# A change to a kernel

A Trainium2 kernel in raw Bass. Each change is traced through the code before it is run; then its result is given, and at the end why.

## The inputs

From the reference program:

~~~python
kernel_name = 'mk_decoder_postln_d2_seqx_r4_91c077'
~~~

The reference program's inputs, by name, type and shape:

~~~text
x: float32 [8, 256, 512]
ctx_2048: float32 [8, 256, 512]
mask_BxSxS2_ff0: float32 [8, 256, 256]
L0_attn_Wq: float32 [512, 2048]
L0_attn_Wk: float32 [512, 1024]
L0_attn_Wv: float32 [512, 1024]
L0_attn_Wg: float32 [512, 8]
L0_attn_Wc: float32 [2048, 512]
L0_attn_bc: float32 [512]
L0_ffn_w_router: float32 [512, 128]
L0_ffn_w_gate: float32 [512, 2048]
L0_ffn_w_up: float32 [512, 2048]
L0_ffn_w_down: float32 [256, 512]
L0_ffn_amplitudes: float32 [128, 8, 2]
L0_ffn_expert_scale: float32 [128]
L0_ffn_shared_w_gate: float32 [512, 512]
L0_ffn_shared_w_up: float32 [512, 512]
L0_ffn_shared_w_down: float32 [512, 512]
L1_attn_Wq: float32 [512, 512]
L1_attn_Wk: float32 [128, 512]
L1_attn_Wv: float32 [128, 512]
L1_attn_memory: float32 [128, 128]
L1_attn_memory_norm: float32 [128, 1]
L1_attn_memory_weight: float32 [1]
L1_xattn_wq: float32 [512, 512]
L1_xattn_bq: float32 [512]
L1_xattn_wk: float32 [512, 512]
L1_xattn_bk: float32 [512]
L1_xattn_wv: float32 [512, 512]
L1_xattn_bv: float32 [512]
L1_xattn_wo: float32 [512, 512]
L1_xattn_bo: float32 [512]
L1_ffn_router_w: float32 [8, 512]
L1_ffn_down_w: float32 [8, 16, 512]
L1_ffn_up_w: float32 [8, 512, 16]
~~~

## The kernel

This version passes the check below. Parts that the changes do not touch are left out, as marked.

~~~python
from contextlib import ExitStack
import numpy as np
import concourse.bass as bass
from concourse import mybir
F32 = mybir.dt.float32
F32R = mybir.dt.float32r
BF16 = mybir.dt.bfloat16
I32 = mybir.dt.int32
ALU = mybir.AluOpType
ACTF = mybir.ActivationFunctionType
AX = mybir.AxisListType
NT = 16
NP = 4
KC = 4
# ... lines 15 to 18 left out
        self.sem, self.base, self.by = sem, base, by
    def upto(self, n):
        return self.sem, self.base + n * self.by
class Steps:
    def __init__(self, e, sem):
        self.e, self.sem, self.n = e, sem, 0
# ... lines 25 to 28 left out
class Rooms:
    def __init__(self):
        self.age, self.left, self.held, self.now, self.of = list(range(-8, 0)), [()] * 8, [False] * 8, 0, {}
    def take(self, key, n=1, pack=False):
        starts = [s for s in range(0, 8, n) if not any(self.held[s:s + n])]
        b = min(starts, key=lambda s: (pack and n == 1 and not self.held[s ^ 1], max(self.age[s:s + n])))
        self.of[key] = b, tuple(dict.fromkeys(t for i in range(b, b + n) for t in self.left[i]))
        self.held[b:b + n] = [True] * n
        return b
    def give(self, key, n, *left):
        b = self.of[key][0]
        self.now += 1
        for i in range(b, b + n):
            self.held[i], self.left[i], self.age[i] = False, left, self.now
    def use(self, key, n, *left, pack=False):
        self.take(key, n, pack)
        self.give(key, n, *left)
    def __getitem__(self, key):
        return self.of[key]
class Kit:
    def __init__(self, nc, ctx, d, out):
        self.nc, self.ctx, self.d, self.out = nc, ctx, d, out
        self.sems, self.told, self.rooms = {}, {}, Rooms()
        self.PS = ctx.enter_context(nc.psum_tensor("PS", [128, 8, 512], F32))
        T = lambda name, shape, dt=F32: ctx.enter_context(nc.sbuf_tensor(name, shape, dt))
        self.xN = T("xN", [128, NT, 512])
        self.idF, self.onesF = T("idF", [128, 128]), T("onesF", [128, 128])
# ... lines 56 to 61 left out
        self.consts = self.flag("pool_consts", 1)
# ... lines 63 to 66 left out
    def flag(self, name, n, by=1):
        f = Flag(self.sem(name), self.told.get(name, 0), by)
        self.told[name] = f.base + n * by
        return f
    def dma(self, name, n=1):
        return self.flag(name, n, 16)
    def tensors(self, stack):
        return lambda name, shape, dt=F32: stack.enter_context(self.nc.sbuf_tensor(name, shape, dt))
    def steps(self, e, name):
# ... lines 76 to 78 left out
class Norm:
    def __init__(self, K, tiles, by_act, *after):
        self.K, self.tiles, self.by_act, self.after = K, list(tiles), by_act, after
# ... lines 82 to 88 left out
        K.normed = self.done.upto(n)
    def stats(self, e, step):
        K = self.K
# ... lines 92 to 95 left out
        for i, t in enumerate(self.tiles):
            for w in self.came[i]:
                e.wait_ge(*w)
            e.bn_stats(K.st[:, i, :], K.xN[:, t, :]).then_inc(step.sem, 1)
# ... lines 100 to 108 left out
        K, n = self.K, len(self.tiles)
# ... lines 110 to 112 left out
    def newton(self, e, step, rounds=2):
        K, n = self.K, len(self.tiles)
        for _ in range(rounds):
# ... lines 116 to 118 left out
            step(e.scalar_tensor_tensor(out=K.ny[:, 0:n], in0=K.nb[:, 0:n], scalar=1.5, in1=K.ny[:, 0:n],
                                        op0=ALU.add, op1=ALU.mult))
    def apply_dve(self, e):
        K = self.K
        for i, t in enumerate(self.tiles):
            e.tensor_scalar(K.xN[:, t, :], K.xN[:, t, :], K.mv[:, i, 0:1], K.ny[:, i:i + 1], ALU.subtract,
                            ALU.mult).then_inc(self.done.sem, 1)
    def hand_over(self, e):
        K, n = self.K, len(self.tiles)
        e.scalar_tensor_tensor(out=K.nc_[:, 0:n], in0=K.mv[:, 0:n, 0], scalar=-1.0, in1=K.ny[:, 0:n],
                               op0=ALU.mult, op1=ALU.mult).then_inc(self.ready.sem, 1)
    def all_dve(self, e, step):
        self.stats(e, step)
        self.seed(e, step)
        self.newton(e, step)
        if self.by_act:
            self.hand_over(e)
        else:
            self.apply_dve(e)
    def apply_act(self, e):
        K = self.K
        e.wait_ge(*self.ready.upto(1))
        for i, t in enumerate(self.tiles):
            e.activation(K.xN[:, t, :], K.xN[:, t, :], ACTF.Identity, bias=K.nc_[:, i:i + 1],
                         scale=K.ny[:, i:i + 1]).then_inc(self.done.sem, 1)
def pair3(hi, lo):
    return ((hi[0], hi[1]), (hi[0], lo[1]), (lo[0], hi[1]))
def constants(K):
    def gpsimd(e):
        step = K.steps(e, "pool_step")
        e.memset(K.onesF[:, :], 1.0)
        e.memset(K.onesel[:, :, :], 0.0)
        step(e.memset(K.idF[:, :], 0.0))
        step(e.affine_select(out=K.idF[:, :], in_=K.idF[:, :], compare_op=ALU.not_equal, fill=1.0, base=0,
                             pattern=[[-1, 128]], channel_multiplier=1))
        e.tensor_copy(K.idB[:, :], K.idF[:, :])
        for i in range(4):
            last = e.memset(K.onesel[:, i, i:i + 1], 1.0)
        last.then_inc(K.consts.sem, 1)
    nothing = lambda e: None
    return nothing, nothing, nothing, gpsimd, nothing
def attention0(K):
    nc, d, PS, xN, idF = K.nc, K.d, K.PS, K.xN, K.idF
    N = 8 * NP
    steps = [(g, p) for g in range(8) for p in range(NP)]
# ... lines 164 to 172 stand in the diff
        A = W("A", [128, 2, 3, 128])
        E = W("E", [128, 2, 384])
        sq = W("sq", [128, 2, 384])
        aT = W("aT", [128, 2, 2, 384])
# ... lines 177 to 201 stand in the diff
    v_mm, v_act, v_dve = K.flag("pe_values", 4 * NT), K.flag("act_values", 2 * NT), K.flag("dve_values", 2 * NT)
    y_mm, y_out = K.flag("pe_attended", 2 * N), K.flag("dve_attended", 2 * N)
# ... lines 204 to 213 stand in the diff
                R.use(("qk", n, m), 1, k_out.upto(n + 1) if m == 1 else q_out.upto(2 * n + 1 + m // 2))
            for j in (0, 1):
                R.use(("gate", n, j), 1, e_exp.upto(2 * n + j + 1))
        if 2 <= n:
            for i in range(4):
                R.use(("out", n - 2, i), 1, o_add.upto(4 * (n - 2) + i + 1))
        if 1 <= n <= N:
            for j in (0, 1):
# ... lines 222 to 228 stand in the diff
            for j in (0, 1):
                R.use(("s", n, j), 2, s_sq.upto(2 * n + j + 1))
        if 1 <= n <= N:
            for h in (0, 1):
                R.use(("t", n - 1, h), 1, t_lo.upto(2 * (n - 1) + h + 1))
    rooms = dict(R.of)
    for t in range(NT):
# ... lines 236 to 261 stand in the diff
                b, left = rooms["qk", n, m]
                for w in left:
# ... lines 264 to 270 stand in the diff
                                      start=kc == 0 and i == 0, stop=kc == KC - 1 and i == 2)
                mm.then_inc(qk_mm.sem, 1)
# ... lines 273 to 286 left out
        def out(n):
            g, p = steps[n]
            for i in range(4):
# ... lines 290 to 297 left out
                for h in (0, 1):
                    for k, (y, w) in enumerate(pair3((yH, CH), (yL, CL))):
# ... lines 300 to 302 left out
        def attend(n):
            g, p = steps[n]
            for j in (0, 1):
# ... lines 306 to 308 left out
                if j == 0 and p == 0:
                    e.wait_ge(*v_act.upto(8 * (g // 2) + 8))
                    e.wait_ge(*v_dve.upto(8 * (g // 2) + 8))
                e.wait_ge(*s_at.upto(2 * n + j + 1))
                t0 = 4 * p + 2 * j
                v0, v1 = V[:, t0, g % 2, 0:129], V[:, t0 + 1, g % 2, 0:129]
                for h in (0, 1):
                    e.matmul(PS[:, b, 130 * h:130 * h + 129], aT[:, j, h, 0:128], v0, start=True, stop=True,
                             skip_group_check=True)
                for h in (0, 1):
                    e.matmul(PS[:, b + 1, 130 * h:130 * h + 129], aT[:, j, h, 128:256], v0, start=True, stop=False,
                             skip_group_check=True)
                    mm = e.matmul(PS[:, b + 1, 130 * h:130 * h + 129], aT[:, j, h, 256:384], v1, start=False,
# ... lines 322 to 337 stand in the diff
            for j in (0, 1):
                b, left = rooms["s", n, j]
# ... lines 340 to 350 left out
        def turn(n):
            for h in (0, 1):
# ... lines 353 to 355 left out
                for i in range(4):
                    j, tt = i // 2, i % 2
                    if h == 0 and tt == 0:
# ... lines 359 to 364 stand in the diff
            if 2 <= n:
                out(n - 2)
            if 1 <= n <= N:
# ... lines 368 to 396 stand in the diff
                b = rooms["qk", n, m][0]
                if m == 0 and n:
# ... lines 399 to 405 left out
                e.wait_ge(*e_mm.upto(2 * n + j + 1))
                e.activation(E[:, j, :], PS[:, b, 0:384], ACTF.Exp).then_inc(e_exp.sem, 1)
# ... lines 408 to 432 stand in the diff
                    e.activation(CH[:, :, :], gC[:, :, :], ACTF.Copy).then_inc(c_hi.sem, 1)
# ... lines 434 to 440 stand in the diff
                        e.wait_ge(*s_at.upto(2 * n + j))
                    e.wait_ge(*s_mm.upto(2 * n + j + 1))
                    e.activation(sq[:, :, :], PS[:, b:b + 2, 0:384], ACTF.Square, scale=SC).then_inc(s_sq.sem, 1)
            if 1 <= n <= N:
                for h in (0, 1):
                    b = rooms["t", n - 1, h][0]
                    if n > 1:
# ... lines 448 to 483 stand in the diff
                e.wait_ge(*(o_add.upto(4 * (n - 4) + i + 1) if n >= 4 else residual.upto(t + 1)))
                e.wait_ge(*o_mm.upto(4 * n + i + 1))
                e.tensor_tensor(xN[:, t, :], PS[:, b, :], xN[:, t, :], ALU.add).then_inc(o_add.sem, 1)
        def attended(n):
            for j in (0, 1):
# ... lines 489 to 491 left out
                e.wait_ge(*y_mm.upto(2 * n + j + 1))
                y = PS[:, b:b + 2, 0:260].rearrange("p a (h c) -> p a h c", h=2)
                step(e.tensor_scalar(nr[:, :, :, :], y[:, :, :, 128:129], 1e-6, None, ALU.add))
# ... lines 495 to 497 left out
        for n in range(N + 2):
            if n < N:
                if n:
                    e.wait_ge(*s_mm.upto(2 * n))
                e.wait_ge(*qk_mm.upto(3 * n + 2))
# ... lines 503 to 523 stand in the diff
                    e.wait_ge(*s_sq.upto(2 * n + j + 1))
                    e.wait_ge(*e_in.upto(2 * n + j + 1))
                    e.tensor_tensor(aT[:, j, :, :], sq[:, :, :], E[:, j:j + 1, :].broadcast_to([128, 2, 384]),
                                    ALU.mult).then_inc(s_at.sem, 1)
            if 1 <= n <= N:
                for h in (0, 1):
                    b = rooms["t", n - 1, h][0]
                    if n > 1:
                        e.wait_ge(*o_mm.upto(4 * (n - 1)))
# ... lines 533 to 538 stand in the diff
        e.memset(UT[:, :], 1.0)
# ... lines 540 to 543 left out
                        pattern=[[1, 128]], channel_multiplier=-1)
# ... lines 545 to 557 stand in the diff
                for j in (0, 1):
# ... lines 559 to 561 left out
                    e.tensor_scalar(A[:, j, 0, :], MSK[:, :], lg[:, c0:c0 + 1], None, ALU.mult)
                    e.tensor_scalar(A[:, j, 1, :], K.onesF[:, :], lg[:, c1:c1 + 1], None, ALU.mult)
                    e.tensor_scalar(A[:, j, 2, :], MSK[:, :], lg[:, c1:c1 + 1], None, ALU.mult).then_inc(a_in.sem, 1)
# ... lines 565 to 568 left out
                if p == NP - 1 and g + 1 < 8:
                    e.wait_ge(*in_qk.upto(g + 2))
                    e.wait_ge(*qk_hi.upto(g + 2))
                    e.tensor_tensor(QKL[:, :, :], gQK[:, :, :], QKH[:, :, :].bitcast(F32),
                                    ALU.subtract).then_inc(qk_lo.sem, 1)
            if n < NP:
# ... lines 575 to 577 left out
                for i in range(4 * n, 4 * n + 4):
                    e.tensor_tensor(xN[:, i, :], xN[:, i, :], bc[:, :], ALU.add).then_inc(residual.sem, 1)
            if 2 <= n:
                g2, p2 = steps[n - 2]
                if p2 == NP - 1 and g2 + 1 < 8:
                    e.wait_ge(*in_c.upto(g2 + 2))
                    e.wait_ge(*c_hi.upto(g2 + 2))
                    e.tensor_tensor(CL[:, :, :], gC[:, :, :], CH[:, :, :].bitcast(F32),
                                    ALU.subtract).then_inc(c_lo.sem, 1)
# ... lines 587 to 606 stand in the diff
            if n < N:
# ... lines 608 to 616 stand in the diff
                if p2 == NP - 1 and g2 + 1 < 8:
                    e.wait_ge(*c_hi.upto(g2 + 1))
                    e.wait_ge(*c_lo.upto(g2 + 1))
                    e.dma_start(gC[:, :, :], d["Wc"][g2 + 1]).then_inc(in_c.sem, 16)
            if n < N:
# ... lines 622 to 629 stand in the diff
    nc, d, PS, xN, idF = K.nc, K.d, K.PS, K.xN, K.idF
    J, U = 8, 2
    ends, came = K.ends, list(K.tx)
    SC = 32.0 ** -0.5
    with ExitStack() as ph:
        W = K.tensors(ph)
# ... lines 636 to 640 left out
        V = [W(f"cV{i}", [128, 2, 512]) for i in range(3)]
# ... lines 642 to 652 left out
    for j in range(J):
# ... lines 654 to 658 left out
        for i in range(8):
            if U == 2 or i % 2 == 0:
                put(base + i - 1, 0, "scores", j, i // (U // 2))
            put(base + i, 1, "soft", j, i)
# ... lines 663 to 674 left out
    in_c, in_v = [K.dma("dma_x%d" % y, 4) for y in (0, 1)], [K.dma("dma_ctx_v%d" % z, 3 - z // 2) for z in range(3)]
# ... lines 676 to 685 left out
    R = K.rooms = Rooms()
    R.take("scores", 4)
    norms = {}
# ... lines 689 to 708 left out
    norms[7] = Norm(K, range(12, 16), True)
    rooms = dict(R.of)
    K.rooms = Rooms()
    spans = ((0, 128), (128, 384))
    def tensor(e):
        for w in ends:
            e.wait_ge(*w)
        e.wait_ge(*K.consts.upto(1))
        for what, j, i in plan:
# ... lines 718 to 752 left out
            elif what == "pv":
# ... lines 754 to 758 left out
                e.wait_ge(*in_v[j % 3].upto(j // 3 + 1))
# ... lines 760 to 816 left out
        step = K.steps(e, "dve_step")
# ... lines 818 to 874 left out
    def gpsimd(e):
        for w in ends:
            e.wait_ge(*w)
        step = K.steps(e, "pool_step")
# ... lines 879 to 883 left out
        for what, j, i in plan:
            y = j % 2
            if what == "context":
                if j >= 2:
                    e.wait_ge(*s_in.upto(16 // U * (j - 1)))
                e.wait_ge(*in_c[y].upto(j // 2 + 1))
                e.tensor_copy(KH[y][:, :, :], cst[y][:, :, :]).then_inc(k_hi.sem, 1)
                e.wait_ge(*k_hi.upto(j + 1))
                e.tensor_tensor(KL[y][:, :, :], cst[y][:, :, :], KH[y][:, :, :].bitcast(F32),
                                ALU.subtract).then_inc(k_lo.sem, 1)
            elif what == "quotient":
# ... lines 895 to 897 left out
                e.tensor_tensor(xN[:, 2 * j + i, :], oN[:, i, :], xN[:, 2 * j + i, :], ALU.add).then_inc(added.sem, 1)
    def sync(e):
        for w in ends:
            e.wait_ge(*w)
        for j in (0, 1):
            e.dma_start(cst[j][:, :, :], d["cT"][:, :, 256 * j:256 * j + 256]).then_inc(in_c[j].sem, 16)
            e.dma_start(V[j][:, :, :], d["c"][:, 2 * j:2 * j + 2, :]).then_inc(in_v[j].sem, 16)
        for j in range(2, J):
            e.wait_ge(*k_lo.upto(j - 1))
            e.dma_start(cst[j % 2][:, :, :], d["cT"][:, :, 256 * j:256 * j + 256]).then_inc(in_c[j % 2].sem, 16)
            if j >= 3:
                e.wait_ge(*a_mm.upto(4 * j - 8))
            e.dma_start(V[j % 3][:, :, :], d["c"][:, 2 * j:2 * j + 2, :]).then_inc(in_v[j % 3].sem, 16)
    K.ends = (n_mm.upto(2 * J), a_out.upto(4 * J), n_out.upto(2 * J), added.upto(2 * J), n_rec.upto(J))
    return tensor, scalar, vector, gpsimd, sync
def experts0(K):
    nc, d, PS, xN, idF = K.nc, K.d, K.PS, K.xN, K.idF
    ends, came = K.ends, list(K.tx)
    with ExitStack() as ph:
        W = K.tensors(ph)
        XH, XL = W("bXH", [128, KC, 2048], F32R), W("bXL", [128, KC, 2048], F32R)
# ... lines 919 to 948 left out
    x_mm, x_hi, x_lo = K.flag("pe_turned", 16), K.flag("act_x_hi", 16), K.flag("dve_x_lo", 16)
# ... lines 950 to 960 left out
    R = K.rooms
# ... lines 962 to 982 left out
        K.tx[t] = (o_add.upto(t + 1),)
    rooms = dict(R.of)
    K.rooms = Rooms()
    norms = [Norm(K, range(4 * p, 4 * p + 4), True) for p in range(NP)]
    def tensor(e):
        for w in ends:
            e.wait_ge(*w)
        def tile(n):
# ... lines 991 to 997 left out
            if k == 0 and t % 4 == 0:
                e.wait_ge(*x_lo.upto(t + 4))
# ... lines 1000 to 1004 left out
        for what, p in seq:
# ... lines 1006 to 1017 left out
            elif what == "route":
# ... lines 1019 to 1023 left out
                e.wait_ge(*x_lo.upto(4 * p + 4))
# ... lines 1025 to 1096 left out
    def scalar(e):
# ... lines 1098 to 1114 left out
        for what, p in seq:
            if what == "turn":
                for kc in range(KC):
                    e.wait_ge(*x_mm.upto(4 * p + kc + 1))
                    e.activation(XH[:, kc, 512 * p:512 * p + 512], PS[:, rooms["turn", p, kc][0], :],
                                 ACTF.Copy).then_inc(x_hi.sem, 1)
# ... lines 1121 to 1163 left out
    def vector(e):
        for w in ends:
            e.wait_ge(*w)
        step = K.steps(e, "dve_step")
# ... lines 1168 to 1175 left out
        e.tensor_tensor(rL, sg[1][:, :, 0:128], rH.bitcast(F32), ALU.subtract).then_inc(r_lo.sem, 1)
# ... lines 1177 to 1187 left out
        for what, p in seq:
            if what == "turn":
                for kc in range(KC):
                    c = slice(512 * p, 512 * p + 512)
                    e.wait_ge(*x_hi.upto(4 * p + kc + 1))
                    e.tensor_tensor(XL[:, kc, c], PS[:, rooms["turn", p, kc][0], :], XH[:, kc, c].bitcast(F32),
                                    ALU.subtract).then_inc(x_lo.sem, 1)
            elif what == "choose":
# ... lines 1196 to 1201 left out
                e.tensor_tensor(pq[:, :, :], lgt, rm[:, :, :].broadcast_to([128, 4, 128]),
                                ALU.subtract).then_inc(c_in.sem, 1)
# ... lines 1204 to 1239 left out
        for t in range(NT):
# ... lines 1241 to 1244 left out
            e.tensor_tensor(tL[:, 0:2, :], PS[:, b, 0:256].rearrange("p (a c) -> p a c", a=2),
                            tH[:, 0:2, :].bitcast(F32), ALU.subtract).then_inc(u_lo.sem, 1)
            e.wait_ge(*u_hi.upto(2 * t + 2))
            e.tensor_tensor(tL[:, 2:6, :], PS[:, b + 1, :].rearrange("p (a c) -> p a c", a=4),
                            tH[:, 2:6, :].bitcast(F32), ALU.subtract).then_inc(u_lo.sem, 1)
# ... lines 1250 to 1254 left out
            e.tensor_tensor(xN[:, t, :], PS[:, rooms["out", t][0], :], xN[:, t, :], ALU.add).then_inc(o_add.sem, 1)
            if t % 4 == 3:
                norms[t // 4].all_dve(e, step)
    def gpsimd(e):
        for w in ends:
            e.wait_ge(*w)
        def split_w(k):
            e.wait_ge(*w_hi.upto(k + 1))
            e.tensor_tensor(WL[k % 2][:, :, :], sg[k % 2][:, :, :], WH[k % 2][:, :, :].bitcast(F32),
                            ALU.subtract).then_inc(w_lo.sem, 1)
# ... lines 1265 to 1267 left out
        for k in range(1, 8):
            if k <= 3:
                e.wait_ge(*d_hi.upto(k))
                e.tensor_tensor(DL[:, 2 * k - 2:2 * k, :], sg[k % 2][:, 0:2, :],
                                DH[:, 2 * k - 2:2 * k, :].bitcast(F32), ALU.subtract).then_inc(d_lo.sem, 1)
# ... lines 1273 to 1300 left out
    K.ends = (o_mm.upto(NT), u_hi.upto(2 * NT), o_add.upto(NT), t_add.upto(7 * NT), w_lo.upto(10))
    return tensor, scalar, vector, gpsimd, sync
def attention1(K):
    nc, d, PS, xN, idF = K.nc, K.d, K.PS, K.xN, K.idF
    J, B = 16, 8
    ends, came = K.ends, list(K.tx)
    with ExitStack() as ph:
        W = K.tensors(ph)
        WH, WL = W("aWH", [128, KC, 768], F32R), W("aWL", [128, KC, 768], F32R)
        PT = W("aPT", [128, 8, 2, 512])
        XH = [W(f"aXH{i}", [128, KC, 256], F32R) for i in range(2)]
        XL = [W(f"aXL{i}", [128, KC, 256], F32R) for i in range(2)]
# ... lines 1313 to 1319 left out
        V = [W(f"aV{i}", [128, 2, 8, 32]) for i in range(3)]
# ... lines 1321 to 1353 left out
    x_mm, x_hi, x_lo = K.flag("pe_turned", B), K.flag("act_x_hi", B), K.flag("dve_x_lo", B)
    k_mm, k_hi, k_lo = K.flag("pe_keys", B), K.flag("act_k_hi", B), K.flag("dve_k_lo", B)
    u_mm, v_in = K.flag("pe_project", B), K.flag("dve_values", B)
    v_mm, v_out = K.flag("pe_values", B), K.flag("act_values", B)
# ... lines 1358 to 1369 left out
    R = K.rooms
    norms = {}
# ... lines 1372 to 1402 left out
    norms[15] = Norm(K, (14, 15), True)
    rooms = dict(R.of)
    K.rooms = Rooms()
# ... lines 1406 to 1528 left out
    def scalar(e):
# ... lines 1530 to 1536 left out
        for what, j, i in plan:
# ... lines 1538 to 1551 left out
            elif what == "query":
                src = PS[:, rooms["query", j, i][0], 0:256]
# ... lines 1554 to 1594 left out
        step = K.steps(e, "dve_step")
# ... lines 1596 to 1625 left out
                e.tensor_copy(vT[:, :], PS[:, rooms["value", bt][0], 0:256]).then_inc(v_in.sem, 1)
# ... lines 1627 to 1669 left out
    def gpsimd(e):
# ... lines 1671 to 1680 left out
        for what, j, i in plan:
# ... lines 1682 to 1699 left out
            elif what in ("memory", "fin"):
                e.wait_ge(*(e_out if what == "memory" else f_out).upto(j + 1))
                for q in (0, 1):
                    t, before = 2 * bt + q, nth[what, j, q][1]
                    c = slice(256 * mp, 256 * mp + 256)
                    src = (am[:, q, :, :].rearrange("p a c -> p (a c)") if what == "memory" else
# ... lines 1706 to 1753 left out
    K.ends = (f_mm.upto(J), p_out.upto(2 * J), f_out.upto(J), added.upto(4 * J))
    return tensor, scalar, vector, gpsimd, sync
def cross1(K):
    nc, d, PS, xN, idF = K.nc, K.d, K.PS, K.xN, K.idF
    J, U = 8, 4
    ends, came = K.ends, list(K.tx)
    INV = float(np.float32(1.0 / np.sqrt(32)))
    with ExitStack() as ph:
        W = K.tensors(ph)
# ... lines 1763 to 1766 left out
        XH = [W(f"xXH{i}", [128, KC, 256], F32R) for i in range(2)]
        XL = [W(f"xXL{i}", [128, KC, 256], F32R) for i in range(2)]
        KH = [W(f"xKH{i}", [128, 4, 256], F32R) for i in range(2)]
        KL = [W(f"xKL{i}", [128, 4, 256], F32R) for i in range(2)]
        V = W("xV", [128, 2, 2, 512])
# ... lines 1772 to 1839 left out
    in_w, in_v, in_q, in_o = K.dma("dma_first"), K.dma("dma_v_weights"), K.dma("dma_xwq"), K.dma("dma_xwo")
    in_b, in_c = K.dma("dma_biases", 4), [K.dma("dma_x%d" % y, 4) for y in (0, 1)]
# ... lines 1842 to 1847 left out
    x_hi, x_lo = K.flag("act_x_hi", J), K.flag("pool_x_lo", J)
    k_mm, k_hi, k_lo = K.flag("pe_keys", 4 * J), K.flag("act_k_hi", 4 * J), K.flag("dve_k_lo", 4 * J)
    v_mm, v_out = K.flag("pe_values", 2 * J), K.flag("dve_values", 2 * J)
# ... lines 1851 to 1861 left out
    R = K.rooms
    R.take("scores", 4)
    norms = {}
# ... lines 1865 to 1917 left out
    norms[7] = Norm(K, range(12, 16), True)
    rooms = dict(R.of)
    K.rooms = Rooms()
# ... lines 1921 to 2141 left out
    def vector(e):
        for w in ends:
            e.wait_ge(*w)
        step = K.steps(e, "dve_step")
# ... lines 2146 to 2153 left out
        for what, j, i in plan:
            y = j % 2
            if what == "weight":
                src, s, _ = weight(i)
# ... lines 2158 to 2165 left out
            elif what == "weights_out" or what == "scale":
# ... lines 2167 to 2169 left out
                steps = so if what == "weights_out" else sx
# ... lines 2171 to 2330 left out
    K.ends = (o_mm.upto(2 * J), q_turned.upto(2 * J), o_turned.upto(2 * J), o_dq.upto(2 * J), o_add.upto(2 * J),
              f_out.upto(8 * J), a_out.upto(4 * J))
    return tensor, scalar, vector, gpsimd, sync
def experts1(K):
    nc, d, PS, xN, idF, out = K.nc, K.d, K.PS, K.xN, K.idF, K.out
    ends, came = K.ends, list(K.tx)
    with ExitStack() as ph:
        W = K.tensors(ph)
        XH, XL = W("fXH", [128, KC, 2048], F32R), W("fXL", [128, KC, 2048], F32R)
# ... lines 2340 to 2354 left out
    x_mm, x_hi, x_lo = K.flag("pe_turned", 16), K.flag("act_x_hi", 16), K.flag("dve_x_lo", 16)
# ... lines 2356 to 2363 left out
    R = K.rooms
# ... lines 2365 to 2379 left out
    norms = []
# ... lines 2381 to 2388 left out
    rooms = dict(R.of)
    K.rooms = Rooms()
    def tensor(e):
# ... lines 2392 to 2436 left out
        def gates(p):
# ... lines 2438 to 2470 left out
    def scalar(e):
# ... lines 2472 to 2490 left out
        def gates(p):
            e.wait_ge(*t_mm.upto(p + 1))
            e.activation(gT[:, p, :], PS[0:8, rooms["gates", p][0], :], ACTF.Copy).then_inc(t_out.sem, 1)
# ... lines 2494 to 2510 left out
        step = K.steps(e, "dve_step")
# ... lines 2512 to 2528 left out
            e.tensor_copy(lT[p % 2][:, :], PS[0:8, rooms["logits", p][0], :]).then_inc(l_out.sem, 1)
# ... lines 2530 to 2573 left out
        step = K.steps(e, "pool_step")
        step(e.memset(R8[:, :], 1.0))
        step(e.affine_select(out=R8[:, :], in_=R8[:, :], compare_op=ALU.is_ge, fill=0.0, base=0, pattern=[[1, 128]],
                             channel_multiplier=-16))
# ... lines 2578 to 2591 left out
        K = Kit(nc, ctx, d, out)
# ... lines 2593 to 2628 left out
        "Wqk": _np.stack([tiles(_np.concatenate([wq[:, 256 * g:256 * g + 256], wk[:, 128 * g:128 * g + 128]], 1))
                          for g in range(8)]),
        "Wv": _np.stack([tiles(wv[:, 256 * g:256 * g + 256]) for g in range(4)]),
        "Wc": _np.stack([tiles(wc[256 * g:256 * g + 256, :]) for g in range(8)]),
        "Wg": tiles(a["L0_attn_Wg"]), "bc": a["L0_attn_bc"],
# ... lines 2634 to 2658 left out
~~~

## The check

Each version is built for the chip and then run in the instruction-level simulator with its race detector on. The run must end, and the outputs must be finite and agree with the reference within bounds. A version can fail by a data race, a semaphore race, a deadlock, NaN or inf, wrong values, a read of memory that it has not written, or a refusal by the build. The simulator fills memory that was never written with NaN and refuses most reads of bytes that still belong to an earlier tile. The race detector takes semaphore waits and drains, with what follows from them, as order. Queue order serves between TensorE's matmuls and transposes, except in the row-tile case below; on another engine it does not order a compute instruction's write after an earlier compute instruction's read, whatever the distance. It also counts as data races, when nothing orders them, two engines on one PSUM bank and 32-partition quadrant, reads included; two matmuls from different row tiles of one tiling mode into one bank and quadrant; and two Pool instructions in which different Q7 cores both read or both write the same 16 partitions, the cores being counted from each operand's start partition. A wait on an engine's compute instruction covers its earlier compute instructions. Most reads of SBUF or PSUM bytes last written under another tensor's name are refused, padding included.

## Change 1, to the kernel above

~~~diff
--- before.py
+++ after.py
@@ -164,9 +164,9 @@
     with ExitStack() as ph:
         W = K.tensors(ph)
         XH, XL = W("aXH", [128, KC, 2048], F32R), W("aXL", [128, KC, 2048], F32R)
-        gQK, gV, gC = W("gQK", [128, KC, 384]), W("gV", [128, KC, 256]), W("gC", [128, 2, 512])
+        gQK, gV, gC = W("gQK", [128, KC, 384]), W("gV", [128, KC, 264]), W("gC", [128, 2, 512])
         QKH, QKL = W("QKH", [128, KC, 384], F32R), W("QKL", [128, KC, 384], F32R)
-        VH, VL = W("VH", [128, KC, 256], F32R), W("VL", [128, KC, 256], F32R)
+        VH, VL = W("VH", [128, KC, 264], F32R), W("VL", [128, KC, 264], F32R)
         CH, CL = W("CH", [128, 2, 512], F32R), W("CL", [128, 2, 512], F32R)
         V = W("V", [128, NT, 2, 130])
         qk = W("qk", [128, 3, 512])
@@ -177,25 +177,20 @@
         yN = W("yN", [128, 2, 2, 2, 128])
         yH, yL = W("yH", [128, 2, 512], F32R), W("yL", [128, 2, 512], F32R)
         lg, lz, l1 = W("lg", [128, NT * 8]), W("lz", [128, NT * 8]), W("l1", [128, NT * 8])
-        wg, wgH, wgL = W("wg", [128, KC, 8]), W("wgH", [128, KC, 8], F32R), W("wgL", [128, KC, 8], F32R)
         MSK, UT, DM = W("MSK", [128, 128]), W("UT", [128, 256]), W("DM", [128, 2, 128])
         bc = W("bc", [128, 512])
         nr, nr2 = W("nr", [128, 2, 2, 1]), W("nr2", [128, 2, 2, 1])
-    xst = [V[:, 8 * i:8 * i + 8, :, :].rearrange("p a b c -> p (a b c)")[:, 0:2048].rearrange("p (k n) -> p k n", k=4)
-           for i in (0, 1)]
+    xst = [xN[:, 4 * p:4 * p + 4, :] for p in range(NP)]
     SC = 128.0 ** -0.5
-    in_wg, in_x0, in_x1 = K.dma("dma_first"), K.dma("dma_x0", 2), K.dma("dma_x1", 2)
-    in_x = (in_x0, in_x1)
-    in_qk, in_v, in_c = K.dma("dma_w", 8), K.dma("dma_v_weights", 4), K.dma("dma_c_weights", 8)
+    in_x = [K.dma("dma_x%d" % p) for p in range(NP)]
+    in_qk, in_v, in_c = K.dma("dma_w", 8), K.dma("dma_v_weights", 5), K.dma("dma_c_weights", 8)
     in_bc, in_res = K.dma("dma_biases"), [K.dma("dma_quarter%d" % p) for p in range(NP)]
     x_hi, x_lo = K.flag("act_x_hi", 4), K.flag("dve_x_lo", 4)
-    g_hi, g_lo = K.flag("act_first_hi", 1), K.flag("dve_first_lo", 1)
-    qk_hi, qk_lo0, qk_lo = K.flag("act_w_hi", 8), K.flag("dve_w_lo", 1), K.flag("pool_w_lo", 7)
-    v_hi, v_lo = K.flag("act_v_hi", 4), K.flag("pool_v_lo", 4)
+    qk_hi, qk_lo = K.flag("act_w_hi", 8), K.flag("pool_w_lo", 8)
+    v_hi, v_lo0, v_lo = K.flag("act_v_hi", 4), K.flag("dve_v_lo", 1), K.flag("pool_v_lo", 3)
     c_hi, c_lo = K.flag("act_c_hi", 8), K.flag("pool_c_lo", 8)
     masks, residual = K.flag("pool_masks", 1), K.flag("pool_residual", NT)
-    lg_mm, lg_out, lg_turned = K.flag("pe_logits", 4), K.flag("dve_logits", 4), K.flag("pe_logits_turned", 4)
-    lz_in, soft, gates = K.flag("dve_gate_in", 1), K.flag("act_softplus", 1), K.flag("dve_gates", 2)
+    lz_in, soft, gates = K.flag("dve_gate_in", NT), K.flag("act_softplus", 1), K.flag("dve_gates", 2)
     qk_mm, q_out, k_out = K.flag("pe_qk", 3 * N), K.flag("act_q", 2 * N), K.flag("dve_q", N)
     a_in, e_mm, e_exp, e_in = K.flag("pool_gate_rows", 2 * N), K.flag("pe_gate", 2 * N), K.flag("act_gate", 2 * N), K.flag("pool_gate", 2 * N)
     s_mm, s_sq, s_at = K.flag("pe_scores", 2 * N), K.flag("act_square", 2 * N), K.flag("dve_powers", 2 * N)
@@ -204,10 +199,8 @@
     t_mm, t_hi, t_lo = K.flag("pe_out_turned", 2 * N), K.flag("act_turned_hi", 2 * N), K.flag("dve_turned_lo", 2 * N)
     o_mm, o_add = K.flag("pe_out", 4 * N), K.flag("dve_out_added", 4 * N)
     R = K.rooms
-    R.take("lg")
-    for p in range(NP):
-        R.use(("lgm", p), 1, lg_out.upto(p + 1))
-    R.give("lg", 1, lz_in.upto(1))
+    for t in range(NT):
+        R.use(("v", 0, t), 1, (v_dve if t % 2 else v_act).upto(t // 2 + 1), lz_in.upto(t + 1))
     for n in range(N + 2):
         if n < N:
             for m in range(3):
@@ -222,7 +215,7 @@
                 R.use(("y", n - 1, j), 2, y_out.upto(2 * (n - 1) + j + 1))
         if n < N:
             g, p = steps[n]
-            if p == 0 and g % 2 == 0:
+            if p == 0 and g % 2 == 0 and g:
                 for t in range(NT):
                     k = NT // 2 * (g // 2) + t // 2 + 1
                     R.use(("v", g, t), 1, (v_dve if t % 2 else v_act).upto(k))
@@ -236,26 +229,6 @@
         K.tx[t] = (o_add.upto(4 * (4 * 7 + t // 4) + t % 4 + 1),)
     norms = [Norm(K, range(4 * p, 4 * p + 4), True) for p in range(NP)]
     def tensor(e):
-        e.wait_ge(*g_hi.upto(1))
-        e.wait_ge(*g_lo.upto(1))
-        e.wait_ge(*K.consts.upto(1))
-        b = rooms["lg"][0]
-        for p in range(NP):
-            b1, left = rooms["lgm", p]
-            for w in left:
-                e.wait_ge(*w)
-            e.wait_ge(*x_hi.upto(p + 1))
-            e.wait_ge(*x_lo.upto(p + 1))
-            for kc in range(KC):
-                for i, (w, x) in enumerate(pair3((wgH, XH), (wgL, XL))):
-                    mm = e.matmul(PS[0:8, b1, :], w[:, kc, :], x[:, kc, 512 * p:512 * p + 512],
-                                  start=kc == 0 and i == 0, stop=kc == KC - 1 and i == 2)
-            mm.then_inc(lg_mm.sem, 1)
-            e.wait_ge(*lg_out.upto(p + 1))
-            for i in range(4):
-                src = aT[0:8, p % 2, 0, 128 * i:128 * i + 128] if i < 3 else aT[0:8, p % 2, 1, 0:128]
-                mm = e.transpose(PS[:, b, 32 * p + 8 * i:32 * p + 8 * i + 8], src, idF[0:8, 0:8])
-            mm.then_inc(lg_turned.sem, 1)
         def project(n):
             g, p = steps[n]
             for m in range(3):
@@ -264,7 +237,7 @@
                     e.wait_ge(*w)
                 if m == 0:
                     e.wait_ge(*qk_hi.upto(g + 1))
-                    e.wait_ge(*(qk_lo.upto(g) if g else qk_lo0.upto(1)))
+                    e.wait_ge(*qk_lo.upto(g + 1))
                 for kc in range(KC):
                     for i, (w, x) in enumerate(pair3((QKH, XH), (QKL, XL))):
                         mm = e.matmul(PS[:, b, :], w[:, kc, 128 * m:128 * m + 128], x[:, kc, 512 * p:512 * p + 512],
@@ -322,16 +295,20 @@
                                   stop=True, skip_group_check=True)
                 mm.then_inc(y_mm.sem, 1)
         def values(g):
+            wide = 256 if g else 264
             for t in range(NT):
                 b, left = rooms["v", g, t]
                 for w in left:
                     e.wait_ge(*w)
                 if t == 0:
                     e.wait_ge(*v_hi.upto(g // 2 + 1))
-                    e.wait_ge(*v_lo.upto(g // 2 + 1))
+                    e.wait_ge(*(v_lo.upto(g // 2) if g else v_lo0.upto(1)))
+                if g == 0 and t % 4 == 0:
+                    e.wait_ge(*x_hi.upto(t // 4 + 1))
+                    e.wait_ge(*x_lo.upto(t // 4 + 1))
                 for kc in range(KC):
                     for i, (x, w) in enumerate(pair3((XH, VH), (XL, VL))):
-                        mm = e.matmul(PS[:, b, 0:256], x[:, kc, 128 * t:128 * t + 128], w[:, kc, :],
+                        mm = e.matmul(PS[:, b, 0:wide], x[:, kc, 128 * t:128 * t + 128], w[:, kc, 0:wide],
                                       start=kc == 0 and i == 0, stop=kc == KC - 1 and i == 2)
                 mm.then_inc(v_mm.sem, 1)
         def scores(n):
@@ -359,6 +336,8 @@
                         e.wait_ge(*y_out.upto(2 * n + j + 1))
                     mm = e.transpose(PS[:, b, 128 * i:128 * i + 128], yN[:, j, tt, h, :], idF[:, :])
                 mm.then_inc(t_mm.sem, 1)
+        e.wait_ge(*K.consts.upto(1))
+        values(0)
         for n in range(N + 2):
             if n < N:
                 project(n)
@@ -368,29 +347,43 @@
                 attend(n - 1)
             if n < N:
                 g, p = steps[n]
-                if p == 0 and g % 2 == 0:
+                if p == 0 and g % 2 == 0 and g:
                     values(g)
                 scores(n)
             if 1 <= n <= N:
                 turn(n - 1)
     def scalar(e):
         step = K.steps(e, "act_step")
-        e.wait_ge(*in_wg.upto(1))
-        e.activation(wgH[:, :, :], wg[:, :, :], ACTF.Copy).then_inc(g_hi.sem, 1)
+        def value(g, t):
+            b = rooms["v", g, t][0]
+            if t == 0 and g:
+                e.wait_ge(*y_mm.upto(8 * g))
+            e.wait_ge(*v_mm.upto(NT * (g // 2) + t + 1))
+            e.activation(V[:, t, :, 0:128], PS[:, b, 0:256].rearrange("p (a c) -> p a c", a=2),
+                         ACTF.Copy).then_inc(v_act.sem, 1)
+        e.wait_ge(*in_v.upto(2))
+        e.activation(VH[:, :, :], gV[:, :, :], ACTF.Copy).then_inc(v_hi.sem, 1)
         for p in range(NP):
-            e.wait_ge(*in_x[p % 2].upto(p // 2 + 1))
-            e.activation(XH[:, :, 512 * p:512 * p + 512], xst[p % 2], ACTF.Copy).then_inc(x_hi.sem, 1)
-            if p == 0:
-                e.wait_ge(*in_qk.upto(1))
-                e.activation(QKH[:, :, :], gQK[:, :, :], ACTF.Copy).then_inc(qk_hi.sem, 1)
-        e.wait_ge(*lz_in.upto(1))
+            e.wait_ge(*in_x[p].upto(1))
+            e.activation(XH[:, :, 512 * p:512 * p + 512], xst[p], ACTF.Copy).then_inc(x_hi.sem, 1)
+            if p:
+                value(0, 4 * p - 4)
+                value(0, 4 * p - 2)
+        e.wait_ge(*in_qk.upto(1))
+        e.activation(QKH[:, :, :], gQK[:, :, :], ACTF.Copy).then_inc(qk_hi.sem, 1)
+        value(0, 12)
+        value(0, 14)
+        e.wait_ge(*lz_in.upto(NT))
         step(e.activation(l1[:, :], lz[:, :], ACTF.Abs))
         step(e.activation(l1[:, :], l1[:, :], ACTF.Exp, scale=-1.0))
         e.activation(l1[:, :], l1[:, :], ACTF.Ln, bias=1.0).then_inc(soft.sem, 1)
-        e.wait_ge(*in_v.upto(1))
-        e.activation(VH[:, :, :], gV[:, :, :], ACTF.Copy).then_inc(v_hi.sem, 1)
         e.wait_ge(*in_c.upto(1))
         e.activation(CH[:, :, :], gC[:, :, :], ACTF.Copy).then_inc(c_hi.sem, 1)
+        def next_values(g):
+            if g + 2 < 8:
+                e.wait_ge(*in_v.upto(g // 2 + 3))
+                e.wait_ge(*v_mm.upto(NT * (g // 2) + NT))
+                e.activation(VH[:, :, 0:256], gV[:, :, 0:256], ACTF.Copy).then_inc(v_hi.sem, 1)
         def project(n):
             g, p = steps[n]
             for m in (0, 2):
@@ -408,25 +401,11 @@
             if p == NP - 1 and g + 1 < 8:
                 e.wait_ge(*in_qk.upto(g + 2))
                 e.activation(QKH[:, :, :], gQK[:, :, :], ACTF.Copy).then_inc(qk_hi.sem, 1)
-        def values(g):
-            for t in range(0, NT, 2):
-                b = rooms["v", g, t][0]
-                if t == 0 and g:
-                    e.wait_ge(*y_mm.upto(8 * g))
-                e.wait_ge(*v_mm.upto(NT * (g // 2) + t + 1))
-                e.activation(V[:, t, :, 0:128], PS[:, b, 0:256].rearrange("p (a c) -> p a c", a=2),
-                             ACTF.Copy).then_inc(v_act.sem, 1)
-            if g + 2 < 8:
-                e.wait_ge(*in_v.upto(g // 2 + 2))
-                e.wait_ge(*v_mm.upto(NT * (g // 2) + NT))
-                e.activation(VH[:, :, :], gV[:, :, :], ACTF.Copy).then_inc(v_hi.sem, 1)
         for n in range(N + 2):
             if n < N:
                 project(n)
             if 2 <= n:
                 g2, p2 = steps[n - 2]
-                if g2 == 7:
-                    norms[p2].apply_act(e)
                 if p2 == NP - 1 and g2 + 1 < 8:
                     e.wait_ge(*in_c.upto(g2 + 2))
                     e.wait_ge(*o_mm.upto(4 * (n - 2) + 4))
@@ -434,7 +413,10 @@
             if n < N:
                 g, p = steps[n]
                 if p == 0 and g % 2 == 0:
-                    values(g)
+                    if g:
+                        for t in range(0, NT, 2):
+                            value(g, t)
+                    next_values(g)
                 for j in (0, 1):
                     b = rooms["s", n, j][0]
                     if 2 * n + j:
@@ -448,36 +430,37 @@
                         e.wait_ge(*o_mm.upto(4 * (n - 1)))
                     e.wait_ge(*t_mm.upto(2 * (n - 1) + h + 1))
                     e.activation(yH[:, h, :], PS[:, b, :], ACTF.Copy).then_inc(t_hi.sem, 1)
+            if 2 <= n and steps[n - 2][0] == 7:
+                norms[steps[n - 2][1]].apply_act(e)
     def vector(e):
         step = K.steps(e, "dve_step")
-        e.wait_ge(*in_wg.upto(1))
-        e.wait_ge(*g_hi.upto(1))
-        e.tensor_tensor(wgL[:, :, :], wg[:, :, :], wgH[:, :, :].bitcast(F32), ALU.subtract).then_inc(g_lo.sem, 1)
-        for p in range(NP):
-            c = slice(512 * p, 512 * p + 512)
-            e.wait_ge(*in_x[p % 2].upto(p // 2 + 1))
-            e.wait_ge(*x_hi.upto(p + 1))
-            e.tensor_tensor(XL[:, :, c], xst[p % 2], XH[:, :, c].bitcast(F32), ALU.subtract).then_inc(x_lo.sem, 1)
-            if p == 0:
-                e.wait_ge(*in_qk.upto(1))
-                e.wait_ge(*qk_hi.upto(1))
-                e.tensor_tensor(QKL[:, :, :], gQK[:, :, :], QKH[:, :, :].bitcast(F32),
-                                ALU.subtract).then_inc(qk_lo0.sem, 1)
-        for p in range(NP):
-            b = rooms["lgm", p][0]
+        def value(g, t):
+            b = rooms["v", g, t][0]
+            if t == 1 and g:
+                e.wait_ge(*y_mm.upto(8 * g))
+            e.wait_ge(*v_mm.upto(NT * (g // 2) + t + 1))
+            e.tensor_copy(V[:, t, :, 0:128], PS[:, b, 0:256].rearrange("p (a c) -> p a c", a=2)).then_inc(v_dve.sem, 1)
+        def logits(t):
+            e.wait_ge(*v_mm.upto(t + 1))
+            e.tensor_scalar(lz[:, 8 * t:8 * t + 8], PS[:, rooms["v", 0, t][0], 256:264], 6.906768, None,
+                            ALU.add).then_inc(lz_in.sem, 1)
+        e.memset(V[:, :, :, 128:129], 1.0).then_inc(gates.sem, 1)
+        e.wait_ge(*v_hi.upto(1))
+        e.tensor_tensor(VL[:, :, :], gV[:, :, :], VH[:, :, :].bitcast(F32), ALU.subtract).then_inc(v_lo0.sem, 1)
+        for p in range(NP + 1):
+            if p < NP:
+                e.wait_ge(*x_hi.upto(p + 1))
+                e.tensor_tensor(XL[:, :, 512 * p:512 * p + 512], xst[p], XH[:, :, 512 * p:512 * p + 512].bitcast(F32),
+                                ALU.subtract).then_inc(x_lo.sem, 1)
             if p:
-                e.wait_ge(*lg_turned.upto(p))
-            e.wait_ge(*lg_mm.upto(p + 1))
-            e.tensor_copy(aT[0:8, p % 2, 0, :], PS[0:8, b, 0:384])
-            e.tensor_copy(aT[0:8, p % 2, 1, 0:128], PS[0:8, b, 384:512]).then_inc(lg_out.sem, 1)
-        e.wait_ge(*lg_turned.upto(NP))
-        e.tensor_scalar(lz[:, :], PS[:, rooms["lg"][0], 0:128], 6.906768, None, ALU.add).then_inc(lz_in.sem, 1)
-        e.wait_ge(*lz_in.upto(1))
+                for t in range(4 * p - 4, 4 * p):
+                    if t % 2:
+                        value(0, t)
+                    logits(t)
+        e.wait_ge(*lz_in.upto(NT))
         e.wait_ge(*soft.upto(1))
         e.scalar_tensor_tensor(out=lg[:, :], in0=lz[:, :], scalar=0.0, in1=l1[:, :], op0=ALU.min,
                                op1=ALU.subtract).then_inc(gates.sem, 1)
-        e.wait_ge(*x_lo.upto(NP))
-        e.memset(V[:, :, :, 128:129], 1.0).then_inc(gates.sem, 1)
         def out(n):
             for i in range(4):
                 b, t = rooms["out", n, i][0], 4 * steps[n][1] + i
@@ -503,21 +486,13 @@
                 e.tensor_copy(qk[:, 1, :], PS[:, rooms["qk", n, 1][0], :]).then_inc(k_out.sem, 1)
             if 2 <= n:
                 out(n - 2)
-                g2, p2 = steps[n - 2]
-                if g2 == 7:
-                    norms[p2].all_dve(e, step)
             if 1 <= n <= N:
                 attended(n - 1)
             if n < N:
                 g, p = steps[n]
-                if p == 0 and g % 2 == 0:
+                if p == 0 and g % 2 == 0 and g:
                     for t in range(1, NT, 2):
-                        b = rooms["v", g, t][0]
-                        if t == 1 and g:
-                            e.wait_ge(*y_mm.upto(8 * g))
-                        e.wait_ge(*v_mm.upto(NT * (g // 2) + t + 1))
-                        e.tensor_copy(V[:, t, :, 0:128],
-                                      PS[:, b, 0:256].rearrange("p (a c) -> p a c", a=2)).then_inc(v_dve.sem, 1)
+                        value(g, t)
                 for j in (0, 1):
                     if n:
                         e.wait_ge(*y_mm.upto(2 * n - 1 + j))
@@ -533,6 +508,8 @@
                     e.wait_ge(*t_hi.upto(2 * (n - 1) + h + 1))
                     e.tensor_tensor(yL[:, h, :], PS[:, b, :], yH[:, h, :].bitcast(F32),
                                     ALU.subtract).then_inc(t_lo.sem, 1)
+            if 2 <= n and steps[n - 2][0] == 7:
+                norms[steps[n - 2][1]].all_dve(e, step)
     def gpsimd(e):
         step = K.steps(e, "pool_step")
         e.memset(MSK[:, :], 1.0)
@@ -545,13 +522,13 @@
         e.affine_select(out=DM[:, :, :], in_=DM[:, :, :], compare_op=ALU.is_ge, fill=0.0, base=0,
                         pattern=[[0, 2], [1, 128]], channel_multiplier=-1).then_inc(masks.sem, 1)
         e.wait_ge(*masks.upto(1))
-        e.wait_ge(*in_v.upto(1))
-        e.wait_ge(*v_hi.upto(1))
-        e.tensor_tensor(VL[:, :, :], gV[:, :, :], VH[:, :, :].bitcast(F32), ALU.subtract).then_inc(v_lo.sem, 1)
+        e.wait_ge(*in_qk.upto(1))
+        e.wait_ge(*qk_hi.upto(1))
+        e.tensor_tensor(QKL[:, :, :], gQK[:, :, :], QKH[:, :, :].bitcast(F32), ALU.subtract).then_inc(qk_lo.sem, 1)
         e.wait_ge(*in_c.upto(1))
         e.wait_ge(*c_hi.upto(1))
         e.tensor_tensor(CL[:, :, :], gC[:, :, :], CH[:, :, :].bitcast(F32), ALU.subtract).then_inc(c_lo.sem, 1)
-        e.wait_ge(*gates.upto(1))
+        e.wait_ge(*gates.upto(2))
         for n in range(N + 2):
             if n < N:
                 g, p = steps[n]
@@ -587,20 +564,16 @@
             if n < N:
                 g, p = steps[n]
                 if p == 0 and g % 2 == 0 and g + 2 < 8:
-                    e.wait_ge(*in_v.upto(g // 2 + 2))
+                    e.wait_ge(*in_v.upto(g // 2 + 3))
                     e.wait_ge(*v_hi.upto(g // 2 + 2))
-                    e.tensor_tensor(VL[:, :, :], gV[:, :, :], VH[:, :, :].bitcast(F32),
+                    e.tensor_tensor(VL[:, :, 0:256], gV[:, :, 0:256], VH[:, :, 0:256].bitcast(F32),
                                     ALU.subtract).then_inc(v_lo.sem, 1)
     def sync(e):
-        e.dma_start(wg[:, :, :], d["Wg"]).then_inc(in_wg.sem, 16)
+        e.dma_start(gV[:, :, 0:256], d["Wv"][0]).then_inc(in_v.sem, 16)
+        e.dma_start(gV[:, :, 256:264], d["Wg"]).then_inc(in_v.sem, 16)
         for p in range(NP):
-            if p >= 2:
-                e.wait_ge(*x_hi.upto(p - 1))
-                e.wait_ge(*x_lo.upto(p - 1))
-            e.dma_start(xst[p % 2], d["xT"][:, :, 512 * p:512 * p + 512]).then_inc(in_x[p % 2].sem, 16)
-            if p == 0:
-                e.dma_start(gQK[:, :, :], d["Wqk"][0]).then_inc(in_qk.sem, 16)
-        e.dma_start(gV[:, :, :], d["Wv"][0]).then_inc(in_v.sem, 16)
+            e.dma_start(xst[p], d["xT"][:, :, 512 * p:512 * p + 512]).then_inc(in_x[p].sem, 16)
+        e.dma_start(gQK[:, :, :], d["Wqk"][0]).then_inc(in_qk.sem, 16)
         e.dma_start(gC[:, :, :], d["Wc"][0]).then_inc(in_c.sem, 16)
         e.dma_start(bc[:, :], d["bc"].rearrange("(a n) -> a n", a=1).broadcast_to([128, 512])).then_inc(in_bc.sem, 16)
         for n in range(N + 2):
@@ -608,9 +581,11 @@
                 g, p = steps[n]
                 if p == NP - 1 and g + 1 < 8:
                     e.wait_ge(*qk_hi.upto(g + 1))
-                    e.wait_ge(*(qk_lo.upto(g) if g else qk_lo0.upto(1)))
+                    e.wait_ge(*qk_lo.upto(g + 1))
                     e.dma_start(gQK[:, :, :], d["Wqk"][g + 1]).then_inc(in_qk.sem, 16)
             if n < NP:
+                e.wait_ge(*x_hi.upto(n + 1))
+                e.wait_ge(*x_lo.upto(n + 1))
                 e.dma_start(xN[:, 4 * n:4 * n + 4, :], d["x"][:, 4 * n:4 * n + 4, :]).then_inc(in_res[n].sem, 16)
             if 2 <= n:
                 g2, p2 = steps[n - 2]
@@ -622,8 +597,8 @@
                 g, p = steps[n]
                 if p == 0 and g % 2 == 0 and g + 2 < 8:
                     e.wait_ge(*v_hi.upto(g // 2 + 1))
-                    e.wait_ge(*v_lo.upto(g // 2 + 1))
-                    e.dma_start(gV[:, :, :], d["Wv"][g // 2 + 1]).then_inc(in_v.sem, 16)
+                    e.wait_ge(*(v_lo.upto(g // 2) if g else v_lo0.upto(1)))
+                    e.dma_start(gV[:, :, 0:256], d["Wv"][g // 2 + 1]).then_inc(in_v.sem, 16)
     K.ends = (o_mm.upto(4 * N), t_hi.upto(2 * N), o_add.upto(4 * N), e_in.upto(2 * N), c_lo.upto(8))
     return tensor, scalar, vector, gpsimd, sync
 def cross0(K):
~~~

### Trace

1. The hunks in order:
 - gV, VH and VL widen from 256 to 264 columns.
 - wg, wgH and wgL go. xst becomes four slices of xN instead of V.
 - Flags: one in_x per p; in_v has 5; qk_lo is all Pool; v_lo0 is on DVE; lz_in has NT; the lg_* flags go.
 - Rooms: the 16 ("v",0,t) uses come first, each leaving v_act or v_dve plus lz_in.
 - tensor: the logits block goes; values(0) runs first, 264 wide; project waits qk_lo.upto(g+1).
 - scalar: value(g,t), a new prologue and next_values; the norms move to the end of the trip.
 - vector: value, logits(t), an early memset of V's column 128; the norms move.
 - gpsimd: the first QKL is here, VL moves out, gates.upto(2).
 - sync: two DMAs fill gV, xT goes into xN, and the x load into xN gets waits.

2. Space. Three tensors grow by 4*8*4 = 128 bytes per partition each, 384 in all. The three removed tensors, wg, wgH and wgL, were 4*8*4 = 128 bytes each. The net is zero.

3. in_v: can a wait be met by the wrong increments? Two DMAs add 16 each, and ACT waits `in_v.upto(2)`, that is 32, which needs both complete. The third DMA is issued after v_hi 1 and v_lo0 1, hence after 32. Then g=0 waits upto(3), g=2 upto(4) and g=4 upto(5), matching the flag's 5. The two destinations, columns 0:256 and 256:264, are disjoint and cover all 264. Closed.

4. xN as staging. `xst[p]` is [128,4,512] and the source `d["xT"][:, :, 512*p:...]` has the same shape. ACT waits in_x[p]. DVE reads xst[p] after `x_hi.upto(p + 1)`, which follows that ACT instruction and so the DMA. Before x overwrites xN[:, 4n:4n+4], sync waits x_hi.upto(n+1) and x_lo.upto(n+1), both readers. Every read is of bytes written under the name xN. Semaphores dma_x0 and dma_x1 return in cross0, whose base comes from `told`, now 16 each. Closed.

5. V column 128. `e.memset(V[:, :, :, 128:129], 1.0)` is now first on DVE. PE in attend waits v_dve.upto(8), a later DVE instruction, which covers the memset. The copies write 0:128 only, so nothing overlaps. Pool reads lg after gates.upto(2), the second increment; the two increments come from one engine in order. Closed.

6. First projection. VH is written by ACT after in_v 32, VL by DVE after v_hi 1, and PE waits v_hi 1 and v_lo0 1. At t=0, 4, 8 and 12 it waits x_hi and x_lo 1, 2, 3 and 4. Output `PS[:, b, 0:264]` is 1056 bytes, inside the 2 KiB bank. Each matmul group has start only at kc=0, i=0. Logits come out token-major, so lz[:, 8t:8t+8] has the old layout 32p+8i. Values agree.

7. Deadlock in the prologue? With eight banks, t=8 reuses the bank of t=0 and waits v_act 1 and lz_in 1.
 - ACT order: VH, XH0, XH1, value 0, value 2, XH2, value 4, value 6, XH3, value 8, value 10, QKH, value 12, value 14.
 - DVE order: memset, VL, XL0, XL1, logits 0, value 1, logits 1, and so on to t=3, XL2, t=4..7, XL3, t=8..11, t=12..15.
 - t=0..3 need x_lo 1 only, so v_mm reaches 4; value 0 and logits 0 run, and XL1 admits t=4..7.
 - t=8 needs x_lo 3, given by XL2 after logits 3, which needs v_mm 4. t=12 needs x_lo 4 (XL3 after t=7's reads, v_mm 8), v_act 3 (value 4) and lz_in 5.
 - t=15 needs v_dve 4 and lz_in 8. All are reachable. No cycle.

8. Who reads one bank of values(0)? For t=0, PE closes the group with v_mm 1. ACT runs `e.wait_ge(*v_mm.upto(NT * (g // 2) + t + 1))`, i.e. v_mm 1, then `e.activation(V[:, t, :, 0:128], PS[:, b, 0:256]...`. DVE runs `e.wait_ge(*v_mm.upto(t + 1))`, also v_mm 1, then `e.tensor_scalar(lz[:, 0:8], PS[:, rooms["v", 0, t][0], 256:264], ...)`. Both use the same room, so the same bank b, and all 128 partitions. The columns are disjoint, but the Trainium skill's PSUM page says two engines on one bank and quadrant collide whichever bytes they touch, reads against reads included.

9. Does anything order these two reads? ACT's value(0,0) follows XH1, and DVE's logits(0) waits x_hi 2, which comes from XH1 and precedes value(0,0) on ACT. That does not order the value read before the logits read. In the other direction, ACT's waits before value(0,0) are in_v, in_x[0], in_x[1] and v_mm; none is lz_in. DVE has no v_act wait in the prologue. The room's `left` has both v_act and lz_in, but only PE waits on them, at t+8.

10. A middle trip, t=6 (bank of t=6, v_mm 7): ACT after XH2, DVE after XL2, value 5 and logits 5; the only common wait is v_mm 7. DVE's XL3 needs x_hi 4, which follows value(0,6) on ACT, but logits(6) is before XL3. The last even one, t=14: ACT after value 12, DVE after logits 13, both on v_mm 15; again no order. For t=12, ACT has QKH in front of it and DVE waits only x_hi 4, older than QKH. Thus all eight even tiles are unordered pairs. Odd tiles have value and logits both on DVE, so no pair of engines arises there.

11. Remaining places. QKL is written by Pool after qk_hi 1, PE waits qk_lo.upto(1), and refills wait qk_lo.upto(g+1): seven refills plus the first make 8. next_values rewrites VH after v_mm 16, 32 and 48, after the last reader. lz_in.upto(NT) precedes Abs, and lg waits soft. The norms, moved behind t_lo and yH, still sit behind o_add through `came`; on the last trip n=N+1 nothing on PE waits for them. No further fault shows.

12. Forecast: the certain fault is the ACT read of columns 0:256 against the DVE read of columns 256:264 in one PSUM bank for even t. No wait orders the pair on any schedule, and the detector counts reads too. No deadlock or bad value is met before it. A PSUM bank conflict is expected, reported as a data race.

Verdict before the run: it fails with a data race (chance of passing: 4 in 100).

### Result

The version failed with a data race.

~~~text
PsumBankConflict: PSUM bank conflict (core 0): Activation READ(PS) and the earlier DVE READ(PS) both use PSUM bank 0, partitions 0-31, and nothing orders them: the earlier instruction is DVE instruction #5 and engine Activation is only synchronized with DVE instructions through #3.
Prior Instruction I-20020 : DVE TensorScalarPtr wait:S[pe_values]>=1 out=[dt.float32@lz_set:[[128, 128], [1, 8]]] in=[dt.float32@PS_set+256:[[4096, 128], [1, 8]], 6.906768] op0=AluOpType.add reverse0=False op1=AluOpType.bypass reverse1=False apply_transpose=False is_tensor_scalar_addr=False is_scalar_tensor_tensor=False is_tensor_tensor_scan=False negate_second_output=False  update:S[dve_gate_in]++1
Current Instruction I-15993 : ACT Activation wait:S[pe_values]>=1 out=[dt.float32@V_set:[[4160, 128], [130, 2], [1, 128]]] in=[dt.float32@PS_set:[[4096, 128], [1, 256]], 0, 1, 0] func=ActivationFunctionType.Copy  update:S[act_values]++1
~~~

## Trying a fix

Steps 8 to 10 found it: I-15993 is ACT's value(0, 0), I-20020 is DVE's logits(0), DVE #5, both behind pe_values 1 on bank 0. ACT knows DVE only through #3, XL0. One dve_gate_in wait in ACT's value covers all eight even tiles.

~~~diff
--- before.py
+++ after.py
@@ -357,4 +357,6 @@
         def value(g, t):
             b = rooms["v", g, t][0]
+            if g == 0:
+                e.wait_ge(*lz_in.upto(t + 1))
             if t == 0 and g:
                 e.wait_ge(*y_mm.upto(8 * g))
~~~

ACT reads an even tile's bank only after logits(t) has finished; odd tiles stay on DVE alone. The new risk is a cycle: XL2 needs XH2, which now follows lz_in 3, but logits(2) comes before XL2. XH3 follows lz_in 7, before XL3, and tiles 12 and 14 need only XH3, already issued. Counts and space are unchanged. What remains is a second fault hidden behind the first. Chance of passing: 88 in 100.

The patched version passed the check.

The run confirms that ACT's new `lz_in.upto(t + 1)` wait orders the even-tile reads without a deadlock; the patched version was not run on a chip. The patch cures the fault. It gives up the overlap of the two reads and holds XH2 behind `logits(2)`. The forecast's "tiles 12 and 14 need only XH3" is false: `lz_in` 13 also needs `v_mm` 13, hence XL3 and the reused bank's `v_act` 3.

## Why change 1 failed

The rule is the one in the Trainium skill's PSUM page: disjoint columns do not help, and read against read counts.

In the kernel before the change, DVE alone read the logits banks, and each values bank had one reader.

A chip would be harmed when the reads overlap: that page measured ScalarE and VectorE reads raising `PSUM_COLLISION`, with mostly wrong data.

The trace in hindsight. The forecast before the first run was right. Steps 8 and 9 decided it. Recounted: eight even tiles are affected, and the waits `v_act` 3 and `lz_in` 5 for t=12 hold. The failing run confirms the tile 0 pair; for the other seven, the gap itself was never reported by a run. The patched version keeps the staging in xN, the two-part gV load, the 264-wide projection and the moved norms, so its pass closes steps 3 to 6 and step 11 for the simulator. The orders listed in step 7 stand, with one more wait in front of each even `value(0, t)` on ACT, and the pass shows no deadlock in them. Step 11's words on `came` rested on left-out lines.

To carry over. When a change packs an extra result into a PSUM bank that another engine already evacuates, list every reader of that bank and 32-partition quadrant by engine: disjoint columns do not separate two engines, and a shared wait on the matmul orders neither read against the other.
